# A change to a kernel

A Trainium2 kernel in raw Bass. Each change is traced through the code before it is run; then its result is given, and at the end why.

## The inputs

From the reference program:

~~~python
kernel_name = 'mk_macaron_d1_jaxref_r8_d90e26'
~~~

The reference program's inputs, by name, type and shape:

~~~text
L0_attn_resid_stream: float32 [4, 512, 128]
L0_attn_attn_mask: int32 [2, 256]
L0_attn_W_q: float32 [16, 128, 64]
L0_attn_W_k: float32 [16, 128, 64]
L0_attn_W_v: float32 [16, 128, 64]
L0_attn_W_o: float32 [16, 64, 128]
L0_attn_b_q: float32 [16, 64]
L0_attn_b_k: float32 [16, 64]
L0_attn_b_v: float32 [16, 64]
L0_attn_b_o: float32 [128]
L0_attn_ln_w: float32 [128]
L0_attn_ln_b: float32 [128]
L0_ffn_ln_g: float32 [128]
L0_ffn_ln_b: float32 [128]
L0_ffn_attn_w: float32 [128, 128]
L0_ffn_attn_b: float32 [128]
L0_ffn_gate_w: float32 [128, 8]
L0_ffn_w1: float32 [8, 128, 512]
L0_ffn_b1: float32 [8, 512]
L0_ffn_w2: float32 [8, 512, 128]
L0_ffn_b2: float32 [8, 128]
L0_ffn_next_w: float32 [128, 128]
L0_ffn_next_b: float32 [128]
~~~

## The kernel

This version passes the check below.

~~~python
from contextlib import ExitStack
import concourse.bass as bass
from concourse import mybir
ALU = mybir.AluOpType
ACT = mybir.ActivationFunctionType
F32 = mybir.dt.float32
F32R = mybir.dt.float32r
P = 128
EPS = 1e-5
NEG = -1e30
BIG = 3e38
def macaron_kernel(nc, resid, W_q, W_k, W_v, W_o, b_q, b_k, b_v, b_o, aln_w, aln_b,
                   ln_g, ln_b, attn_w, attn_b, w1, b1, w2, b2, next_w, next_b, out):
    B, S, D = resid.shape
    H, _, DH = W_q.shape
    E, _, DFF = w1.shape
    NT = B * S // P
    TB = S // P
    FC = DFF // P
    NP = H // 2
    MB = NT // E
    G = B * NP
    SCALE = DH ** -0.5
    CPP = 2 * TB
    assert D == P and 2 * DH == P and S == 512 and MB == 2 and TB == 4 and NP == 8
    PT_CHUNKS = [[(0, 0)], [(1, 0), (3, 384)], [(2, 0)]]
    PT_WIDTH = [512, 512, 256]
    PT_AT = [0, 512, 1024]
    PT_OF_KEY = {0: 0, 1: 512, 3: 896, 2: 1024}
    Q_AT = [0, 128, 384, 768]
    HW = 1280
    NW = 4
    C_LNG, C_LNB, C_ATTNB, C_NEXTB, C_ALNW, C_ALNB = range(6)
    C_B2 = 6
    C_B1 = C_B2 + E
    C_BQ = C_B1 + E * FC
    C_BK = C_BQ + NP
    NCONST = C_BK + NP
    PEELED = 5
    PAIRS_OF_SEQUENCES = ((0, 2), (1, 3))
    def misc(b, p, what):
        if isinstance(b, int) and b == 0 and p < 2:
            return 4 + 4 * p + ("k", "q", "v", "x").index(what)
        if p < 2:
            return b * 26 + (4 + 3 * p + ("k", "q", "v", "out").index(what))
        if p == 2:
            return b * 26 + (11 + ("out", "k", "q", "v").index(what))
        return b * 26 + (15 + 3 * (p - 3) + ("k", "q", "v").index(what))
    LAST_OUT = misc(B - 1, 6, "v")
    NORMS = [(b, which) for pair in PAIRS_OF_SEQUENCES for which in (0, 1) for b in pair]
    NORMS += [(0, 0), (2, 0), (0, 1), (2, 1), (1, 0), (1, 1), (3, 0), (3, 1)]
    LOOP_NORMS = len(NORMS)
    def norms_up_to(phase, b, which):
        if phase < 2:
            return NORMS.index((b, which), 8 * phase) + 1
        return LOOP_NORMS + 2 * b + which + 1
    with ExitStack() as ctx:
        def sb(name, shape, dt=F32):
            return ctx.enter_context(nc.sbuf_tensor(name, shape, dt))
        def sem(name):
            return ctx.enter_context(nc.semaphore(name))
        banks = [ctx.enter_context(nc.psum_tensor(f"bank{i}", [P, 512], F32)) for i in range(8)]
        ident = sb("ident", [P, P])
        mask = sb("mask", [P, S])
        const_rows = sb("const_rows", [NCONST, P])
        consts = sb("consts", [P, NCONST])
        half_pow = sb("half_pow", [P, TB])
        bv_row = sb("bv_row", [P, H * DH])
        bo_row = sb("bo_row", [P, D])
        wproj_hi = sb("wproj_hi", [P, 3, H * DH], F32R)
        wproj_lo = sb("wproj_lo", [P, 3, H * DH], F32R)
        wo = sb("wo", [P, NP, D])
        wattn = sb("wattn", [P, D])
        wnext = sb("wnext", [P, D])
        w1_sb = sb("w1_sb", [P, NW, DFF])
        w2_sb = sb("w2_sb", [P, NW, FC, D])
        x_res = sb("x_res", [P, NT, D])
        x_norm = sb("x_norm", [P, NT, D])
        x_norm2 = sb("x_norm2", [P, NT, D])
        stats = sb("stats", [P, 2, TB, 6])
        st_sum, st_diff, st_m2, st_mean, st_diff2, st_var4, st_var, st_rstd = (
            sb(f"st_{name}", [P, 2, TB]) for name in ("sum", "diff", "m2", "mean", "diff2", "var4", "var", "rstd"))
        xT = sb("xT", [P, B, S])
        x0T = sb("x0T", [P, B, S])
        xT_hi = sb("xT_hi", [P, B, S], F32R)
        xT_lo = sb("xT_lo", [P, B, S], F32R)
        xcur_hi = sb("xcur_hi", [P, S], F32R)
        xcur_lo = sb("xcur_lo", [P, S], F32R)
        oT = sb("oT", [P, 2, S])
        q_hi = sb("q_hi", [P, 2, S], F32R)
        q_lo = sb("q_lo", [P, 2, S], F32R)
        k_hi = sb("k_hi", [P, 2, S], F32R)
        k_lo = sb("k_lo", [P, 2, S], F32R)
        v_sb = sb("v_sb", [P, TB, H * DH])
        prob = sb("prob", [P, 2, 2, HW])
        probT = sb("probT", [P, 2, 2, HW])
        wproj = probT[:].rearrange("p a b c -> p (a b c)")[:, 0:3 * H * DH].rearrange("p (i c) -> p i c", i=3)
        hT = prob[:].rearrange("p a b c -> p (a b c)")[:, 0:2 * FC * MB * P].rearrange("p (a c t) -> p a c t", a=2, c=FC)
        yT = x_norm[:].rearrange("p (b t) d -> p b (t d)", b=B)
        neg_max = sb("neg_max", [P, 2, CPP])
        row_sum = sb("row_sum", [P, 2, CPP])
        row_rec = sb("row_rec", [P, 2, CPP])
        zT = sb("zT", [P, NP, S])
        x_in = sem("x_in")
        rows_in = sem("rows_in")
        bv_in = sem("bv_in")
        bo_in = sem("bo_in")
        bo_added = sem("bo_added")
        wproj_in = sem("wproj_in")
        wo_in = sem("wo_in")
        wdense_in = sem("wdense_in")
        expert_in = [sem(f"expert_in{i}") for i in range(NW)]
        pool_init = sem("pool_init")
        ident_ready = sem("ident_ready")
        mask_ready = sem("mask_ready")
        wsplit_hi = sem("wsplit_hi")
        wsplit_ready = sem("wsplit_ready")
        consts_T = sem("consts_T")
        consts_ready = sem("consts_ready")
        stats_done = sem("stats_done")
        norm_math = sem("norm_math")
        var_ready = sem("var_ready")
        rstd_ready = sem("rstd_ready")
        normed = sem("normed")
        nT_full = sem("nT_full")
        x0T_full = sem("x0T_full")
        nT_ready = sem("nT_ready")
        x0T_ready = sem("x0T_ready")
        attn_full = sem("attn_full")
        xattn_ready = sem("xattn_ready")
        h_full = sem("h_full")
        h_ready = sem("h_ready")
        y_full = sem("y_full")
        y_ready = sem("y_ready")
        next_full = sem("next_full")
        o_ready = sem("o_ready")
        oback_full = sem("oback_full")
        resid_done = sem("resid_done")
        out_done = sem("out_done")
        xin_full = sem("xin_full")
        xin_ready = sem("xin_ready")
        xhi_ready = sem("xhi_ready")
        xlo_ready = sem("xlo_ready")
        xcur_in = sem("xcur_in")
        misc_full = sem("misc_full")
        misc_free = sem("misc_free")
        qk_hi_ready = sem("qk_hi_ready")
        s_full = sem("s_full")
        s_masked = sem("s_masked")
        exp_done = sem("exp_done")
        rec_ready = sem("rec_ready")
        prob_ready = sem("prob_ready")
        pt_full = [sem("pt_full0"), sem("pt_full1")]
        pt_evac = [sem("pt_evac0"), sem("pt_evac1")]
        pv_done = sem("pv_done")
        z_ready = sem("z_ready")
        MISC = banks[0]
        SCORE = banks[1:5]
        PT = banks[5:7]
        ZT = banks[7]
        X0_BANK = [banks[1], banks[3]]
        N_BANK = [banks[2], banks[4]]
        H_BANK = [banks[5:7], (banks[0], banks[7])]
        Y_BANK = [banks[1], banks[2]]
        O_BANK = [banks[0], banks[7]]
        x_dram = resid.rearrange("b (t p) d -> p (b t) d", p=P)
        out_dram = out.rearrange("b (t p) d -> p (b t) d", p=P)
        def walk(eng, step):
            for p in range(PEELED):
                step(0, p)
            with eng.Fori(0, B - 1) as b:
                for p in range(PEELED, NP):
                    step(b, p)
                for p in range(PEELED):
                    step(b + 1, p)
            for p in range(PEELED, NP):
                step(B - 1, p)
        def first(b, p, n):
            return isinstance(b, int) and b * NP + p < n
        def last(b, p):
            return isinstance(b, int) and b == B - 1 and p == NP - 1
        def last_b(b):
            return isinstance(b, int) and b == B - 1
        def before(b, p, n):
            return (b, p - n) if p >= n else (b - 1, p - n + NP)
        block = ctx.enter_context(nc.Block())
        @block.sync
        def _(sp):
            for b in (0, 2, 1, 3):
                sp.dma_start(x_res[:, b * TB:(b + 1) * TB, :], x_dram[:, b * TB:(b + 1) * TB, :]).then_inc(x_in, 16)
            row = lambda v: v.rearrange("(a d) -> a d", d=P)
            for at, src in ((C_LNG, row(ln_g)), (C_LNB, row(ln_b)), (C_ATTNB, row(attn_b)), (C_NEXTB, row(next_b)),
                            (C_ALNW, row(aln_w)), (C_ALNB, row(aln_b)), (C_B2, b2),
                            (C_B1, b1.rearrange("e (c d) -> (e c) d", d=P)),
                            (C_BQ, b_q.rearrange("(j t) e -> j (t e)", t=2)),
                            (C_BK, b_k.rearrange("(j t) e -> j (t e)", t=2))):
                sp.dma_start(const_rows[at:at + src.shape[0], :], src).then_inc(rows_in, 16)
            sp.dma_start(wattn[:], attn_w).then_inc(wdense_in, 16)
            sp.dma_start(wnext[:], next_w).then_inc(wdense_in, 16)
            def load_expert(f, e):
                if f * E + e >= NW:
                    sp.wait_ge(y_full, f * E + e - NW + 1)
                sp.dma_start(w1_sb[:, e % NW, :], w1[e]).then_inc(expert_in[e % NW], 16)
                sp.dma_start(w2_sb[:, e % NW, :, :], w2[e].rearrange("(c p) d -> p c d", p=P)
                             ).then_inc(expert_in[e % NW], 16)
            for e in range(NW):
                load_expert(0, e)
            for i, w in enumerate((W_q, W_k, W_v)):
                sp.dma_start(wproj[:, i, :].rearrange("p (h e) -> p h e", h=H),
                             w.rearrange("h d e -> d h e")).then_inc(wproj_in, 16)
            sp.dma_start(wo[:], W_o.rearrange("(j t) e d -> (t e) j d", t=2)).then_inc(wo_in, 16)
            sp.dma_start(bv_row[:], b_v.rearrange("(a h) e -> a (h e)", a=1).broadcast_to([P, H * DH])
                         ).then_inc(bv_in, 16)
            sp.dma_start(bo_row[:], row(b_o).broadcast_to([P, D])).then_inc(bo_in, 16)
            for e in range(NW, E):
                load_expert(0, e)
            def stage_x(b):
                for dst, src in ((xcur_hi, xT_hi), (xcur_lo, xT_lo)):
                    sp.dma_start(dst[:].bitcast(F32), src[:, bass.ds(b, 1), :].rearrange("p a s -> p (a s)").bitcast(F32)
                                 ).then_inc(xcur_in, 16)
            sp.wait_ge(xhi_ready, 1)
            sp.wait_ge(xlo_ready, 1)
            stage_x(0)
            for e in range(NW):
                load_expert(1, e)
            sp.wait_ge(xlo_ready, B)
            with sp.Fori(1, B) as b:
                sp.wait_ge(misc_free, b * 26 + (misc(0, 5, "v") + 1 - 26))
                stage_x(b)
            for e in range(NW, E):
                load_expert(1, e)
            for n, b in enumerate((0, 2, 1, 3)):
                sp.wait_ge(resid_done, B + n + 1)
                sp.dma_start(out_dram[:, b * TB:(b + 1) * TB, :], x_res[:, b * TB:(b + 1) * TB, :]).then_inc(out_done, 16)
            sp.wait_ge(out_done, 16 * B)
        @block.gpsimd
        def _(pool):
            pool.memset(ident[:], 0.0).then_inc(pool_init, 1)
            pool.memset(mask[:], 0.0).then_inc(pool_init, 1)
            pool.memset(half_pow[:], -0.5).then_inc(pool_init, 1)
            pool.wait_ge(pool_init, 3)
            pool.affine_select(out=ident[:], in_=ident[:], compare_op=ALU.not_equal, fill=1.0, base=0,
                               pattern=[[-1, P]], channel_multiplier=1).then_inc(ident_ready, 1)
            tri = mask[:, S - P:S]
            pool.affine_select(out=tri, in_=tri, compare_op=ALU.is_ge, fill=NEG, base=0,
                               pattern=[[-1, P]], channel_multiplier=1).then_inc(mask_ready, 1)
            def rstd(n, par):
                pool.wait_ge(var_ready, n + 1)
                pool.tensor_tensor(st_rstd[:, par, :], st_var[:, par, :], half_pow[:], ALU.pow).then_inc(rstd_ready, 1)
            for n in range(8):
                rstd(n, n % 2)
            pool.wait_ge(wproj_in, 48)
            for i in range(3):
                pool.tensor_copy(wproj_hi[:, i, :], wproj[:, i, :]).then_inc(wsplit_hi, 1)
            for i in range(3):
                pool.wait_ge(wsplit_hi, i + 1)
                pool.tensor_tensor(wproj_lo[:, i, :], wproj[:, i, :], wproj_hi[:, i, :],
                                   ALU.subtract).then_inc(wsplit_ready, 1)
            for n in range(8, 12):
                rstd(n, n % 2)
            def add_bo(b):
                pool.wait_ge(normed, TB * norms_up_to(1, b, 0))
                for t in range(b * TB, (b + 1) * TB):
                    pool.tensor_tensor(x_res[:, t, :], x_res[:, t, :], bo_row[:], ALU.add).then_inc(bo_added, 1)
            pool.wait_ge(bo_in, 16)
            def divide(g, p, half):
                pool.wait_ge(rec_ready, g * 2 + (half + 1))
                for s in range(4 * half, 4 * half + 4):
                    qi, h = TB - 1 - s // 2, s % 2
                    chunk = prob[:, p % 2, h, Q_AT[qi]:Q_AT[qi] + P * (qi + 1)]
                    pool.tensor_tensor(chunk, chunk, row_rec[:, p % 2, s:s + 1].broadcast_to([P, P * (qi + 1)]),
                                       ALU.mult).then_inc(prob_ready, 1)
            def step(b, p):
                g = b * NP + p
                if not first(b, p, 1):
                    divide(g - 1, p + 1, 1)
                divide(g, p, 0)
                if isinstance(b, int) and b == 0 and p < 2:
                    rstd(12 + 2 * p, 0)
                    rstd(13 + 2 * p, 1)
                    add_bo(2 * p + 1)
                    add_bo(2 * p)
                if p in (2, 3) and not first(b, p, NP):
                    rstd(b * 2 + (LOOP_NORMS - 2 + p - 2), p - 2)
            walk(pool, step)
            divide(G - 1, NP - 1, 1)
            rstd(LOOP_NORMS + 2 * B - 2, 0)
            rstd(LOOP_NORMS + 2 * B - 1, 1)
        @block.scalar
        def _(act):
            def norm_affine(f, k):
                for j, b in enumerate(PAIRS_OF_SEQUENCES[k]):
                    act.wait_ge(nT_full, 4 * f + 2 * k + j + 1)
                    act.activation(xT[:, b, :], N_BANK[j][:], ACT.Identity, scale=consts[:, C_LNG:C_LNG + 1],
                                   bias=consts[:, C_LNB:C_LNB + 1]).then_inc(nT_ready, 1)
            def ffn(f):
                def hidden(e):
                    par = e % 2
                    for c in range(FC):
                        if c % 2 == 0:
                            act.wait_ge(h_full, ((f * E + e) * FC + c) // 2 + 1)
                        act.activation(hT[:, par, c, :], H_BANK[par][c // 2][:, (c % 2) * 256:(c % 2) * 256 + 256],
                                       ACT.Gelu, bias=consts[:, C_B1 + e * FC + c:C_B1 + e * FC + c + 1]
                                       ).then_inc(h_ready, 1)
                def output(e):
                    k, i = e // TB, e % TB
                    act.wait_ge(y_full, f * E + e + 1)
                    act.activation(yT[:, k:k + 3:2, i * P:(i + 1) * P],
                                   Y_BANK[e % 2][:, 0:MB * P].rearrange("p (m t) -> p m t", m=MB), ACT.Identity,
                                   bias=consts[:, C_B2 + e:C_B2 + e + 1]).then_inc(y_ready, 1)
                def experts(k):
                    hidden(TB * k)
                    for e in range(TB * k, TB * k + TB):
                        if e + 1 < TB * k + TB:
                            hidden(e + 1)
                        output(e)
                def last_gelu(k):
                    for j in range(2):
                        n = 4 * f + 2 * k + j
                        act.wait_ge(next_full, n + 1)
                        if n >= 2:
                            act.wait_ge(oback_full, n - 1)
                        act.activation(oT[:, j, :], O_BANK[j][:], ACT.Gelu,
                                       bias=consts[:, C_NEXTB:C_NEXTB + 1]).then_inc(o_ready, 1)
                if f == 0:
                    norm_affine(0, 0)
                experts(0)
                norm_affine(f, 1)
                last_gelu(0)
                experts(1)
                if f == 0:
                    for j, b in enumerate((0, 2)):
                        act.wait_ge(xin_ready, j + 1)
                        high(b)
                last_gelu(1)
            def high(b):
                act.copy(xT_hi[:, b, :], xT[:, b, :]).then_inc(xhi_ready, 1)
            act.wait_ge(consts_T, 1)
            act.copy(consts[:], banks[7][:, 0:NCONST]).then_inc(consts_ready, 1)
            act.wait_ge(consts_ready, 1)
            ffn(0)
            def qk_high(use, hi, par, col):
                act.wait_ge(misc_full, use + 1)
                act.activation(hi[:, par, :], MISC[:], ACT.Identity, bias=consts[:, col:col + 1]).then_inc(qk_hi_ready, 1)
            def exp_chunk(g, p, s):
                qi, h = TB - 1 - s // 2, s % 2
                act.wait_ge(s_masked, g * CPP + s + 1)
                chunk = prob[:, p % 2, h, Q_AT[qi]:Q_AT[qi] + P * (qi + 1)]
                act.activation(chunk, chunk, ACT.Exp, bias=neg_max[:, p % 2, s:s + 1], scale=-1.0,
                               accum_out=row_sum[:, p % 2, s:s + 1]).then_inc(exp_done, 1)
            def evac_pt(b, p, k):
                g = b * NP + p
                act.wait_ge(pt_full[1], g * 3 + k // 2 + 1)
                h, c = k // 3, k % 3
                act.copy(probT[:, p % 2, h, PT_AT[c]:PT_AT[c] + PT_WIDTH[c]], PT[1][:, 0:PT_WIDTH[c]]).then_inc(pt_evac[1], 1)
            def evac_z(b, p):
                act.wait_ge(pv_done, b * NP + p + 1)
                if p == 0 and not first(b, p, NP):
                    act.wait_ge(misc_full, misc(b, 2, "out") + 1)
                act.copy(zT[:, p, :], ZT[:]).then_inc(z_ready, 1)
            def step(b, p):
                g = b * NP + p
                nxt, par = (p + 1) % NP, (p + 1) % 2
                exp_chunk(g, p, 0)
                exp_chunk(g, p, 1)
                if not last(b, p):
                    qk_high(misc(b, p, "k"), k_hi, par, C_BK + nxt)
                exp_chunk(g, p, 2)
                exp_chunk(g, p, 3)
                if not first(b, p, 2):
                    evac_z(*before(b, p, 2))
                if not last(b, p):
                    qk_high(misc(b, p, "q"), q_hi, par, C_BQ + nxt)
                exp_chunk(g, p, 4)
                exp_chunk(g, p, 5)
                if not first(b, p, 1):
                    evac_pt(*before(b, p, 1), 1)
                    evac_pt(*before(b, p, 1), 3)
                exp_chunk(g, p, 6)
                exp_chunk(g, p, 7)
                if not first(b, p, 1):
                    evac_pt(*before(b, p, 1), 5)
                if isinstance(b, int) and b == 0 and p < 2:
                    act.wait_ge(misc_free, misc(0, p, "x") + 1)
                    high(2 * p + 1)
            qk_high(2, k_hi, 0, C_BK)
            qk_high(3, q_hi, 0, C_BQ)
            walk(act, step)
            evac_z(B - 1, NP - 2)
            for k in (1, 3, 5):
                evac_pt(B - 1, NP - 1, k)
            norm_affine(1, 0)
            evac_z(B - 1, NP - 1)
            ffn(1)
        @block.vector
        def _(dve):
            def tile(x, b, t):
                if isinstance(b, int):
                    return x[:, b * TB + t, :]
                return x[:, bass.ds(b * TB + t, 1), :].rearrange("p a d -> p (a d)")
            def norm_stats(n, par, b, src):
                for t in range(TB):
                    dve.bn_stats(stats[:, par, t, :], tile(src, b, t)).then_inc(stats_done, 1)
                dve.wait_ge(stats_done, n * TB + TB)
                mean_e, m2_e, mean_o, m2_o = (stats[:, par, :, k] for k in (1, 2, 4, 5))
                total, diff, m2, mean, diff2, var4, var = (
                    x[:, par, :] for x in (st_sum, st_diff, st_m2, st_mean, st_diff2, st_var4, st_var))
                dve.tensor_tensor(total, mean_e, mean_o, ALU.add).then_inc(norm_math, 1)
                dve.tensor_tensor(diff, mean_e, mean_o, ALU.subtract).then_inc(norm_math, 1)
                dve.tensor_tensor(m2, m2_e, m2_o, ALU.add).then_inc(norm_math, 1)
                dve.wait_ge(norm_math, n * 6 + 2)
                dve.tensor_tensor(diff2, diff, diff, ALU.mult).then_inc(norm_math, 1)
                dve.tensor_scalar(mean, total, 0.5, None, ALU.mult).then_inc(norm_math, 1)
                dve.wait_ge(norm_math, n * 6 + 4)
                dve.scalar_tensor_tensor(var4, m2, 4.0 / D, diff2, ALU.mult, ALU.add).then_inc(norm_math, 1)
                dve.wait_ge(norm_math, n * 6 + 6)
                dve.tensor_scalar(var, var4, 0.25, EPS, ALU.mult, ALU.add).then_inc(var_ready, 1)
            def norm_apply(n, par, b, src, dst):
                dve.wait_ge(rstd_ready, n + 1)
                for t in range(TB):
                    dve.tensor_scalar(tile(dst, b, t), tile(src, b, t), st_mean[:, par, t:t + 1],
                                      st_rstd[:, par, t:t + 1], ALU.subtract, ALU.mult).then_inc(normed, 1)
            def norm_pair(n, pair):
                for j in range(2):
                    norm_stats(n + j, j, pair[j], x_res)
                for j in range(2):
                    norm_apply(n + j, j, pair[j], x_res, x_norm)
                    dve.wait_ge(normed, TB * (n + j + 1))
                    norm_stats(n + 2 + j, j, pair[j], x_norm)
                for j in range(2):
                    norm_apply(n + 2 + j, j, pair[j], x_norm, x_norm2)
            def front(f, k):
                for j, b in enumerate(PAIRS_OF_SEQUENCES[k]):
                    dve.wait_ge(x0T_full, 4 * f + 2 * k + j + 1)
                    dve.tensor_scalar(x0T[:, b, :], X0_BANK[j][:], consts[:, C_ATTNB:C_ATTNB + 1], None,
                                      ALU.add).then_inc(x0T_ready, 1)
            def front_add(f, k):
                for j, b in enumerate(PAIRS_OF_SEQUENCES[k]):
                    dve.wait_ge(attn_full, 4 * f + 2 * k + j + 1)
                    dve.wait_ge(x0T_ready, 4 * f + 2 * k + j + 1)
                    dve.tensor_tensor(x0T[:, b, :], N_BANK[j][:], x0T[:, b, :], ALU.add).then_inc(xattn_ready, 1)
            def residual(f, k):
                for j, b in enumerate(PAIRS_OF_SEQUENCES[k]):
                    dve.wait_ge(oback_full, 4 * f + 2 * k + j + 1)
                    tiles = x_res[:, b * TB:(b + 1) * TB, :].rearrange("p t d -> p (t d)")
                    dve.scalar_tensor_tensor(tiles, O_BANK[j][:], 0.5, tiles, ALU.mult, ALU.add).then_inc(resid_done, 1)
            def x_affine(b, bank):
                return dve.tensor_scalar(xT[:, b, :], bank[:], consts[:, C_ALNW:C_ALNW + 1],
                                         consts[:, C_ALNB:C_ALNB + 1], ALU.mult, ALU.add)
            def x_low(b, n):
                dve.wait_ge(xhi_ready, n)
                dve.tensor_tensor(xT_lo[:, b, :], xT[:, b, :], xT_hi[:, b, :], ALU.subtract).then_inc(xlo_ready, 1)
            dve.wait_ge(x_in, 16 * B)
            norm_pair(0, (0, 2))
            dve.wait_ge(consts_ready, 1)
            front(0, 0)
            front_add(0, 0)
            norm_pair(4, (1, 3))
            front(0, 1)
            front_add(0, 1)
            residual(0, 0)
            dve.wait_ge(resid_done, 2)
            norm_pair(8, (0, 2))
            for j, b in enumerate((0, 2)):
                dve.wait_ge(xin_full, j + 1)
                x_affine(b, banks[3 + j]).then_inc(xin_ready, 1)
            for j, b in enumerate((0, 2)):
                x_low(b, j + 1)
            residual(0, 1)
            dve.wait_ge(resid_done, B)
            dve.wait_ge(bv_in, 16)
            dve.wait_ge(mask_ready, 1)
            chunks_wanted = dve.alloc_register("chunks_wanted")
            dve.reg_mov(chunks_wanted, PEELED * CPP + 1)
            def evac_v(t, half, use):
                dve.wait_ge(misc_full, use + 1)
                cols = slice(half * 512, half * 512 + 512)
                dve.tensor_tensor(v_sb[:, t, cols], MISC[:], bv_row[:, cols], ALU.add).then_inc(misc_free, 1)
            def qk_low(count, lo, hi, par, col):
                dve.wait_ge(qk_hi_ready, count)
                dve.scalar_tensor_tensor(lo[:, par, :], MISC[:], consts[:, col:col + 1], hi[:, par, :],
                                         ALU.add, ALU.subtract).then_inc(misc_free, 1)
            def mask_max(b, p, s, *also):
                g = b * NP + p
                qi, h = TB - 1 - s // 2, s % 2
                w = P * (qi + 1)
                wanted = g * CPP + s + 1 if isinstance(g, int) else dve.snap(chunks_wanted)
                for other in also:
                    dve.wait_ge(*other)
                dve.wait_ge(s_full, wanted)
                if not isinstance(g, int):
                    dve.reg_add(chunks_wanted, chunks_wanted, 1)
                dve.tensor_tensor_reduce(prob[:, p % 2, h, Q_AT[qi]:Q_AT[qi] + w], SCORE[s % 4][:, 0:w],
                                         mask[:, S - w:S], -SCALE, BIG, ALU.add, ALU.min,
                                         neg_max[:, p % 2, s:s + 1]).then_inc(s_masked, 1)
            def reciprocals(g, p, half):
                dve.wait_ge(exp_done, g * CPP + (4 * half + 4))
                cols = slice(4 * half, 4 * half + 4)
                dve.reciprocal(row_rec[:, p % 2, cols], row_sum[:, p % 2, cols]).then_inc(rec_ready, 1)
            def evac_pt(b, p, k):
                g = b * NP + p
                dve.wait_ge(pt_full[0], g * 3 + k // 2 + 1)
                h, c = k // 3, k % 3
                dve.tensor_copy(probT[:, p % 2, h, PT_AT[c]:PT_AT[c] + PT_WIDTH[c]], PT[0][:, 0:PT_WIDTH[c]]
                                ).then_inc(pt_evac[0], 1)
            def add_out(b, half, use):
                dve.wait_ge(misc_full, use + 1)
                tiles = x_res[:, bass.ds(b * TB + half * 2, 2), :].rearrange("p t d -> p (t d)")
                dve.tensor_tensor(tiles, MISC[:, 0:2 * P], tiles, ALU.add).then_inc(misc_free, 1)
            def step(b, p):
                g = b * NP + p
                nxt, par = (p + 1) % NP, (p + 1) % 2
                if first(b, p, 3) and p == 2:
                    dve.wait_ge(bo_added, NT)
                peeled_start = isinstance(b, int) and b == 0 and p < 2
                norms = not first(b, p, NP)
                n = b * 2 + (LOOP_NORMS - 2)
                if norms and p == 2:
                    add_out(b - 1, 1, misc(b, 2, "out"))
                mask_max(b, p, 0)
                mask_max(b, p, 1)
                if not first(b, p, 1):
                    reciprocals(g - 1, par, 1)
                if not last(b, p):
                    qk_low(g * 2 + 3, k_lo, k_hi, par, C_BK + nxt)
                mask_max(b, p, 2)
                mask_max(b, p, 3)
                reciprocals(g, p % 2, 0)
                if not last(b, p):
                    qk_low(g * 2 + 4, q_lo, q_hi, par, C_BQ + nxt)
                if peeled_start:
                    norm_stats(12 + 2 * p, 0, 2 * p + 1, x_res)
                mask_max(b, p, 4)
                mask_max(b, p, 5)
                if not first(b, p, 1):
                    evac_pt(*before(b, p, 1), 0)
                if not (last_b(b) and p >= 6):
                    half, t = (1, p - 2) if 2 <= p <= 5 else (0, (p - 6) % NP)
                    evac_v(t, half, misc(b, p, "v"))
                if not first(b, p, 1):
                    evac_pt(*before(b, p, 1), 2)
                if peeled_start:
                    norm_apply(12 + 2 * p, 0, 2 * p + 1, x_res, x_norm)
                    dve.wait_ge(normed, TB * (13 + 2 * p))
                    norm_stats(13 + 2 * p, 1, 2 * p + 1, x_norm)
                if norms and p == 3:
                    norm_apply(n, 0, b - 1, x_res, x_norm)
                mask_max(b, p, 6, *[(normed, n * TB + TB)] * (norms and p == 3))
                mask_max(b, p, 7)
                if not first(b, p, 1):
                    evac_pt(*before(b, p, 1), 4)
                if peeled_start:
                    norm_apply(13 + 2 * p, 1, 2 * p + 1, x_norm, x_norm2)
                    dve.wait_ge(misc_full, misc(0, p, "x") + 1)
                    x_affine(2 * p + 1, MISC).then_inc(misc_free, 1)
                    x_low(2 * p + 1, 3 + p)
                if norms and p == 1:
                    add_out(b - 1, 0, misc(b, 1, "out"))
                if norms and p == 2:
                    norm_stats(n, 0, b - 1, x_res)
                if norms and p == 3:
                    norm_stats(n + 1, 1, b - 1, x_norm)
                if norms and p == 4:
                    norm_apply(n + 1, 1, b - 1, x_norm, x_norm2)
            for t in range(2):
                evac_v(t, 0, t)
            qk_low(1, k_lo, k_hi, 0, C_BK)
            qk_low(2, q_lo, q_hi, 0, C_BQ)
            walk(dve, step)
            reciprocals(G - 1, (NP - 1) % 2, 1)
            for k in (0, 2, 4):
                evac_pt(B - 1, NP - 1, k)
            front(1, 0)
            front_add(1, 0)
            for half in range(2):
                add_out(B - 1, half, LAST_OUT + half)
            dve.wait_ge(misc_free, LAST_OUT + 2)
            n = LOOP_NORMS + 2 * B - 2
            norm_stats(n, 0, B - 1, x_res)
            norm_apply(n, 0, B - 1, x_res, x_norm)
            dve.wait_ge(normed, n * TB + TB)
            norm_stats(n + 1, 1, B - 1, x_norm)
            norm_apply(n + 1, 1, B - 1, x_norm, x_norm2)
            front(1, 1)
            front_add(1, 1)
            residual(1, 0)
            residual(1, 1)
        @block.tensor
        def _(pe):
            def split_matmul(out_ap, hi_w, lo_w, hi_x, lo_x):
                pe.matmul(out_ap, lo_w, hi_x, start=True, stop=False)
                pe.matmul(out_ap, hi_w, lo_x, start=False, stop=False)
                return pe.matmul(out_ap, hi_w, hi_x, start=False, stop=True)
            def transpose_tiles(bank, src):
                for t in range(TB):
                    ins = pe.transpose(bank[:, t * P:(t + 1) * P], src(t), ident[:])
                return ins
            def front_transposes(f, k):
                pair = PAIRS_OF_SEQUENCES[k]
                if k == 1:
                    pe.wait_ge(y_ready, f * E + TB)
                for which, bank, full in ((0, X0_BANK, x0T_full), (1, N_BANK, nT_full)):
                    src = (x_norm, x_norm2)[which]
                    for j, b in enumerate(pair):
                        pe.wait_ge(normed, TB * norms_up_to(2 * f, b, which))
                        transpose_tiles(bank[j], lambda t: src[:, b * TB + t, :]).then_inc(full, 1)
            def attn_dense(f, k):
                for j, b in enumerate(PAIRS_OF_SEQUENCES[k]):
                    pe.wait_ge(nT_ready, 4 * f + 2 * k + j + 1)
                    pe.matmul(N_BANK[j][:], wattn[:], xT[:, b, :], start=True, stop=True).then_inc(attn_full, 1)
            def hidden(f, e):
                par, k, i = e % 2, e // TB, e % TB
                pe.wait_ge(expert_in[e % NW], 32 * (f * E // NW + e // NW + 1))
                x_e = x0T[:, k:k + 3:2, i * P:(i + 1) * P]
                for c in range(FC):
                    ins = pe.matmul(H_BANK[par][c // 2][:, (c % 2) * 256:(c % 2) * 256 + 256].rearrange(
                        "p (m t) -> p m t", m=MB), w1_sb[:, e % NW, c * P:(c + 1) * P], x_e, start=True, stop=True)
                    if c % 2 == 1:
                        ins.then_inc(h_full, 1)
            def output(f, e):
                par = e % 2
                if e % TB >= 2:
                    pe.wait_ge(y_ready, f * E + e - 1)
                for c in range(FC):
                    pe.wait_ge(h_ready, (f * E + e) * FC + c + 1)
                    ins = pe.matmul(Y_BANK[par][:, 0:MB * P], w2_sb[:, e % NW, c, :], hT[:, par, c, :],
                                    start=(c == 0), stop=(c == FC - 1))
                ins.then_inc(y_full, 1)
            def experts(f, k):
                pe.wait_ge(xattn_ready, 4 * f + 2 * k + 2)
                hidden(f, TB * k)
                for e in range(TB * k, TB * k + TB):
                    if e + 1 < TB * k + TB:
                        if k == 1 and e == TB:
                            pe.wait_ge(resid_done, 4 * f + 2)
                        if f == 1 and e == 0:
                            pe.wait_ge(misc_free, LAST_OUT + 2)
                        hidden(f, e + 1)
                    output(f, e)
            def next_dense(f, k):
                pe.wait_ge(y_ready, f * E + TB * k + TB)
                for j, b in enumerate(PAIRS_OF_SEQUENCES[k]):
                    pe.matmul(O_BANK[j][:], wnext[:], yT[:, b, :], start=True, stop=True).then_inc(next_full, 1)
            def back(f, k):
                for j in range(2):
                    pe.wait_ge(o_ready, 4 * f + 2 * k + j + 1)
                    transpose_tiles(O_BANK[j], lambda t: oT[:, j, t * P:(t + 1) * P]).then_inc(oback_full, 1)
            def ffn_from_experts(f):
                experts(f, 0)
                front_transposes(f, 1)
                next_dense(f, 0)
                attn_dense(f, 1)
                back(f, 0)
                experts(f, 1)
            pe.wait_ge(ident_ready, 1)
            pe.wait_ge(rows_in, 16 * 10)
            pe.transpose(banks[7][:, 0:NCONST], const_rows[:], ident[0:NCONST, 0:NCONST]).then_inc(consts_T, 1)
            pe.wait_ge(consts_ready, 1)
            front_transposes(0, 0)
            pe.wait_ge(wdense_in, 32)
            attn_dense(0, 0)
            ffn_from_experts(0)
            for j, b in enumerate((0, 2)):
                pe.wait_ge(normed, TB * norms_up_to(1, b, 1))
                transpose_tiles(banks[3 + j], lambda t: x_norm2[:, b * TB + t, :]).then_inc(xin_full, 1)
            next_dense(0, 1)
            back(0, 1)
            def project_v(t, half, use):
                if use > 0 if isinstance(use, int) else True:
                    pe.wait_ge(misc_free, use)
                cols = slice(half * 512, half * 512 + 512)
                rows = slice(t * P, (t + 1) * P)
                split_matmul(MISC[:], xcur_hi[:, rows], xcur_lo[:, rows],
                             wproj_hi[:, 2, cols], wproj_lo[:, 2, cols]).then_inc(misc_full, 1)
            def project_qk(b, p, which, use):
                pe.wait_ge(misc_free, use)
                cols = slice(p * P, (p + 1) * P)
                x_hi, x_lo = (x[:, bass.ds(b, 1), :].rearrange("p a s -> p (a s)") for x in (xT_hi, xT_lo))
                split_matmul(MISC[:], wproj_hi[:, which, cols], wproj_lo[:, which, cols],
                             x_hi, x_lo).then_inc(misc_full, 1)
            def scores(b, p, qi):
                g = b * NP + p
                s = 2 * (TB - 1 - qi)
                if not (first(b, p, 1) and s < 4):
                    pe.wait_ge(s_masked, g * CPP + (s - 2))
                w = max(P * (qi + 1), 256)
                q = slice(qi * P, (qi + 1) * P)
                for n, (a, c) in enumerate(((q_lo, k_hi), (q_hi, k_lo), (q_hi, k_hi))):
                    for h in range(2):
                        rows = slice(h * DH, (h + 1) * DH)
                        ins = pe.matmul(SCORE[(s + h) % 4][:, 0:w], a[rows, p % 2, q], c[rows, p % 2, 0:w],
                                        start=(n == 0), stop=(n == 2))
                        if n == 2:
                            ins.then_inc(s_full, 1)
            def transposes(b, p, k):
                g = b * NP + p
                h, c = k // 3, k % 3
                pe.wait_ge(prob_ready, g * CPP + (7 if h == 0 else 8))
                if not (first(b, p, 1) and k < 2):
                    pe.wait_ge(pt_evac[k % 2], g * 3 + k // 2)
                for key, at in PT_CHUNKS[c]:
                    for qi in range(key, TB):
                        ins = pe.transpose(PT[k % 2][:, at + (qi - key) * P:at + (qi - key + 1) * P],
                                           prob[:, p % 2, h, Q_AT[qi] + key * P:Q_AT[qi] + (key + 1) * P], ident[:])
                ins.then_inc(pt_full[k % 2], 1)
            def times_v(b, p):
                g = b * NP + p
                for e in range(2):
                    pe.wait_ge(pt_evac[e], g * 3 + 3)
                if isinstance(g, int) and g > 0:
                    pe.wait_ge(z_ready, g)
                for key in range(TB):
                    w = S - key * P
                    for h in range(2):
                        cols = slice(p * P + h * DH, p * P + (h + 1) * DH)
                        ins = pe.matmul(ZT[h * DH:(h + 1) * DH, key * P:S], v_sb[:, key, cols],
                                        probT[:, p % 2, h, PT_OF_KEY[key]:PT_OF_KEY[key] + w],
                                        start=(key == 0), stop=(key == TB - 1))
                ins.then_inc(pv_done, 1)
            def out_proj(b, half, use):
                pe.wait_ge(misc_free, use)
                if half == 0:
                    pe.wait_ge(z_ready, b * NP + NP)
                for t in range(2):
                    tokens = slice((2 * half + t) * P, (2 * half + t + 1) * P)
                    for p in range(NP):
                        ins = pe.matmul(MISC[:, t * P:(t + 1) * P], zT[:, p, tokens], wo[:, p, :],
                                        start=(p == 0), stop=(p == NP - 1))
                ins.then_inc(misc_full, 1)
            def step(b, p):
                nb, nxt = (b, p + 1) if p + 1 < NP else (b + 1, 0)
                for k in range(2):
                    use = 2 + k if first(b, p, 1) else misc(*before(b, p, 1), "kq"[k])
                    pe.wait_ge(misc_free, use + 1)
                if p == 2 and not first(b, p, NP):
                    out_proj(b - 1, 1, misc(b, p, "out"))
                scores(b, p, 3)
                if not last(b, p):
                    project_qk(nb, nxt, 1, misc(b, p, "k"))
                scores(b, p, 2)
                if not first(b, p, 2):
                    times_v(*before(b, p, 2))
                if not last(b, p):
                    project_qk(nb, nxt, 0, misc(b, p, "q"))
                scores(b, p, 1)
                if not first(b, p, 1):
                    transposes(*before(b, p, 1), 0)
                    transposes(*before(b, p, 1), 1)
                if not (last_b(b) and p >= 6):
                    if p == 6:
                        pe.wait_ge(xcur_in, b * 32 + 64)
                    half, t = (1, p - 2) if 2 <= p <= 5 else (0, (p - 6) % NP)
                    project_v(t, half, misc(b, p, "v"))
                if not first(b, p, 1):
                    transposes(*before(b, p, 1), 2)
                    transposes(*before(b, p, 1), 3)
                if p == 1 and not first(b, p, NP):
                    out_proj(b - 1, 0, misc(b, p, "out"))
                scores(b, p, 0)
                if not first(b, p, 1):
                    transposes(*before(b, p, 1), 4)
                    transposes(*before(b, p, 1), 5)
                if isinstance(b, int) and b == 0 and p < 2:
                    pe.wait_ge(normed, TB * norms_up_to(1, 2 * p + 1, 1))
                    pe.wait_ge(misc_free, misc(0, p, "x"))
                    transpose_tiles(MISC, lambda t: x_norm2[:, (2 * p + 1) * TB + t, :]).then_inc(misc_full, 1)
            pe.wait_ge(wsplit_ready, 3)
            pe.wait_ge(xcur_in, 32)
            pe.wait_ge(resid_done, B - 1)
            for t in range(2):
                project_v(t, 0, t)
            pe.wait_ge(wo_in, 16)
            project_qk(0, 0, 1, 2)
            project_qk(0, 0, 0, 3)
            walk(pe, step)
            times_v(B - 1, NP - 2)
            for k in range(6):
                transposes(B - 1, NP - 1, k)
            front_transposes(1, 0)
            times_v(B - 1, NP - 1)
            out_proj(B - 1, 0, LAST_OUT)
            attn_dense(1, 0)
            out_proj(B - 1, 1, LAST_OUT + 1)
            ffn_from_experts(1)
            next_dense(1, 1)
            back(1, 1)
_INS = ['L0_attn_resid_stream', 'L0_attn_W_q', 'L0_attn_W_k', 'L0_attn_W_v', 'L0_attn_W_o', 'L0_attn_b_q',
        'L0_attn_b_k', 'L0_attn_b_v', 'L0_attn_b_o', 'L0_attn_ln_w', 'L0_attn_ln_b', 'L0_ffn_ln_g', 'L0_ffn_ln_b',
        'L0_ffn_attn_w', 'L0_ffn_attn_b', 'L0_ffn_w1', 'L0_ffn_b1', 'L0_ffn_w2', 'L0_ffn_b2', 'L0_ffn_next_w',
        'L0_ffn_next_b']
def kernel(**inputs):
    import numpy as _np
    import concourse.bacc as _bacc
    from concourse import mybir as _mybir
    from concourse.bass_utils import run_bass_kernel_spmd as _run
    nc = _bacc.Bacc("TRN2", target_bir_lowering=False, num_devices=1)
    arrays, args = {}, []
    for name in _INS:
        a = _np.ascontiguousarray(inputs[name])
        arrays[f"in_{name}"] = a
        args.append(nc.dram_tensor(f"in_{name}", a.shape, _mybir.dt.from_np(a.dtype), kind="ExternalInput").ap())
    shape = inputs['L0_attn_resid_stream'].shape
    args.append(nc.dram_tensor("out_x", shape, _mybir.dt.float32, kind="ExternalOutput").ap())
    macaron_kernel(nc, *args)
    r = _run(nc, [arrays], core_ids=[0])
    return r.results[0]["out_x"]
~~~

## The check

Each version is built for the chip and then run in the instruction-level simulator with its race detector on. The run must end, and the outputs must be finite and agree with the reference within bounds. A version can fail by a data race, a semaphore race, a deadlock, NaN or inf, wrong values, a read of memory that it has not written, or a refusal by the build. The simulator fills memory that was never written with NaN and refuses most reads of bytes that still belong to an earlier tile.

## Change 1, to the kernel above

~~~diff
--- before.py
+++ after.py
@@ -361,25 +361,27 @@
             def step(b, p):
                 g = b * NP + p
                 nxt, par = (p + 1) % NP, (p + 1) % 2
+                before_1 = not first(b, p, 1)
+                if not last(b, p):
+                    qk_high(misc(b, p, "k"), k_hi, par, C_BK + nxt)
                 exp_chunk(g, p, 0)
                 exp_chunk(g, p, 1)
+                exp_chunk(g, p, 2)
                 if not last(b, p):
-                    qk_high(misc(b, p, "k"), k_hi, par, C_BK + nxt)
-                exp_chunk(g, p, 2)
+                    qk_high(misc(b, p, "q"), q_hi, par, C_BQ + nxt)
+                if before_1:
+                    evac_pt(*before(b, p, 1), 1)
                 exp_chunk(g, p, 3)
+                if before_1:
+                    evac_pt(*before(b, p, 1), 3)
                 if not first(b, p, 2):
                     evac_z(*before(b, p, 2))
-                if not last(b, p):
-                    qk_high(misc(b, p, "q"), q_hi, par, C_BQ + nxt)
                 exp_chunk(g, p, 4)
                 exp_chunk(g, p, 5)
-                if not first(b, p, 1):
-                    evac_pt(*before(b, p, 1), 1)
-                    evac_pt(*before(b, p, 1), 3)
+                if before_1:
+                    evac_pt(*before(b, p, 1), 5)
                 exp_chunk(g, p, 6)
                 exp_chunk(g, p, 7)
-                if not first(b, p, 1):
-                    evac_pt(*before(b, p, 1), 5)
                 if isinstance(b, int) and b == 0 and p < 2:
                     act.wait_ge(misc_free, misc(0, p, "x") + 1)
                     high(2 * p + 1)
@@ -515,39 +517,49 @@
                 peeled_start = isinstance(b, int) and b == 0 and p < 2
                 norms = not first(b, p, NP)
                 n = b * 2 + (LOOP_NORMS - 2)
+                before_1 = not first(b, p, 1)
+                if norms and p == 3:
+                    norm_apply(n, 0, b - 1, x_res, x_norm)
+                if before_1:
+                    reciprocals(g - 1, par, 1)
                 if norms and p == 2:
                     add_out(b - 1, 1, misc(b, 2, "out"))
                 mask_max(b, p, 0)
                 mask_max(b, p, 1)
-                if not first(b, p, 1):
-                    reciprocals(g - 1, par, 1)
                 if not last(b, p):
                     qk_low(g * 2 + 3, k_lo, k_hi, par, C_BK + nxt)
                 mask_max(b, p, 2)
                 mask_max(b, p, 3)
-                reciprocals(g, p % 2, 0)
-                if not last(b, p):
-                    qk_low(g * 2 + 4, q_lo, q_hi, par, C_BQ + nxt)
                 if peeled_start:
                     norm_stats(12 + 2 * p, 0, 2 * p + 1, x_res)
                 mask_max(b, p, 4)
                 mask_max(b, p, 5)
-                if not first(b, p, 1):
+                if before_1:
                     evac_pt(*before(b, p, 1), 0)
-                if not (last_b(b) and p >= 6):
-                    half, t = (1, p - 2) if 2 <= p <= 5 else (0, (p - 6) % NP)
-                    evac_v(t, half, misc(b, p, "v"))
-                if not first(b, p, 1):
+                if not last(b, p):
+                    qk_low(g * 2 + 4, q_lo, q_hi, par, C_BQ + nxt)
+                if before_1:
                     evac_pt(*before(b, p, 1), 2)
                 if peeled_start:
                     norm_apply(12 + 2 * p, 0, 2 * p + 1, x_res, x_norm)
                     dve.wait_ge(normed, TB * (13 + 2 * p))
                     norm_stats(13 + 2 * p, 1, 2 * p + 1, x_norm)
+                also = []
+                if norms and p == 2:
+                    also = [(misc_free, misc(b, 2, "out") + 1)]
                 if norms and p == 3:
-                    norm_apply(n, 0, b - 1, x_res, x_norm)
-                mask_max(b, p, 6, *[(normed, n * TB + TB)] * (norms and p == 3))
+                    also = [(normed, n * TB + TB)]
+                mask_max(b, p, 6, *also)
+                reciprocals(g, p % 2, 0)
                 mask_max(b, p, 7)
-                if not first(b, p, 1):
+                if norms and p == 4:
+                    norm_apply(n + 1, 1, b - 1, x_norm, x_norm2)
+                if norms and p == 2:
+                    norm_stats(n, 0, b - 1, x_res)
+                if not (last_b(b) and p >= 6):
+                    half, t = (1, p - 2) if 2 <= p <= 5 else (0, (p - 6) % NP)
+                    evac_v(t, half, misc(b, p, "v"))
+                if before_1:
                     evac_pt(*before(b, p, 1), 4)
                 if peeled_start:
                     norm_apply(13 + 2 * p, 1, 2 * p + 1, x_norm, x_norm2)
@@ -556,12 +568,8 @@
                     x_low(2 * p + 1, 3 + p)
                 if norms and p == 1:
                     add_out(b - 1, 0, misc(b, 1, "out"))
-                if norms and p == 2:
-                    norm_stats(n, 0, b - 1, x_res)
                 if norms and p == 3:
                     norm_stats(n + 1, 1, b - 1, x_norm)
-                if norms and p == 4:
-                    norm_apply(n + 1, 1, b - 1, x_norm, x_norm2)
             for t in range(2):
                 evac_v(t, 0, t)
             qk_low(1, k_lo, k_hi, 0, C_BK)
@@ -732,34 +740,35 @@
                 for k in range(2):
                     use = 2 + k if first(b, p, 1) else misc(*before(b, p, 1), "kq"[k])
                     pe.wait_ge(misc_free, use + 1)
+                before_1 = not first(b, p, 1)
+                scores(b, p, 3)
                 if p == 2 and not first(b, p, NP):
                     out_proj(b - 1, 1, misc(b, p, "out"))
-                scores(b, p, 3)
+                scores(b, p, 2)
                 if not last(b, p):
                     project_qk(nb, nxt, 1, misc(b, p, "k"))
-                scores(b, p, 2)
                 if not first(b, p, 2):
                     times_v(*before(b, p, 2))
+                scores(b, p, 1)
                 if not last(b, p):
                     project_qk(nb, nxt, 0, misc(b, p, "q"))
-                scores(b, p, 1)
-                if not first(b, p, 1):
+                if before_1:
                     transposes(*before(b, p, 1), 0)
                     transposes(*before(b, p, 1), 1)
+                scores(b, p, 0)
+                if before_1:
+                    transposes(*before(b, p, 1), 2)
+                    transposes(*before(b, p, 1), 3)
                 if not (last_b(b) and p >= 6):
                     if p == 6:
                         pe.wait_ge(xcur_in, b * 32 + 64)
                     half, t = (1, p - 2) if 2 <= p <= 5 else (0, (p - 6) % NP)
                     project_v(t, half, misc(b, p, "v"))
-                if not first(b, p, 1):
-                    transposes(*before(b, p, 1), 2)
-                    transposes(*before(b, p, 1), 3)
+                if before_1:
+                    transposes(*before(b, p, 1), 4)
+                    transposes(*before(b, p, 1), 5)
                 if p == 1 and not first(b, p, NP):
                     out_proj(b - 1, 0, misc(b, p, "out"))
-                scores(b, p, 0)
-                if not first(b, p, 1):
-                    transposes(*before(b, p, 1), 4)
-                    transposes(*before(b, p, 1), 5)
                 if isinstance(b, int) and b == 0 and p < 2:
                     pe.wait_ge(normed, TB * norms_up_to(1, 2 * p + 1, 1))
                     pe.wait_ge(misc_free, misc(0, p, "x"))
~~~

### Trace

1. Inventory, in the diff's order.
 - Scalar `step`: `qk_high` for k moves to the front and q's moves after `exp_chunk` 2. `evac_pt` 1, 3 and 5 move earlier, and `evac_z` moves behind q's high part. Touched: MISC, PT[1], ZT, `qk_hi_ready`, `pt_evac[1]`, `z_ready`, `exp_done`.
 - Vector `step`, first hunk: `norm_apply(n, 0, ...)` for p == 3 and `reciprocals(g - 1, par, 1)` move to the front. `reciprocals(g, p % 2, 0)` moves from after `mask_max` 3 to between `mask_max` 6 and 7. `qk_low` for q and `evac_v` move later. `also` gains a `misc_free` wait at p == 2. p == 4's `norm_apply` and p == 2's `norm_stats` move up behind `mask_max` 7. Touched: `row_rec`, `rec_ready`, `normed`, `misc_free`, x_res, x_norm.
 - Vector, second hunk: the old places of those two norm calls are removed.
 - Tensor `step`: all `scores` calls move earlier. `out_proj` half 1 comes after `scores` 3, project k after `scores` 2, q after `scores` 1, and `transposes` and `out_proj` half 0 move later. Touched: MISC, SCORE, PT, `s_full`, `pt_full`, `misc_full`.
 - The gpsimd block has no hunk.

2. Scalar hunk: ZT reuse. Inside the Fori loop, `times_v` skips its `z_ready` wait because `isinstance(g, int)` is false. Does moving `evac_z` behind `qk_high` for q leave ZT unprotected? `times_v` of g-2 waits `pt_evac[1] >= (g-2)*3+3`, which is `evac_pt(..., 5)` in scalar step g-1. That call stands after `evac_z` of g-3 in the same step, and the ScalarE queue is strict FIFO by the Trainium skill's PSUM page. The increment therefore follows that evacuation, and `pe.wait_ge(pt_evac[e], g * 3 + 3)` closes it.

3. Scalar hunk: does `qk_high` at the front block? It waits for `misc_full` of k. The tensor engine reaches project k after `scores` 3, `out_proj` at p == 2, and `scores` 2, whose wait is `s_masked >= 8g`, met by the vector engine's previous step. Project k needs `misc_free` of the preceding use, which is `evac_v` (or the x or out use) of the previous step. Nothing in that list needs the scalar engine's step g, so there is no cycle.

4. Vector hunk: `reciprocals(g - 1, par, 1)` at the front waits `exp_done >= 8(g-1)+8`, the last exp of the scalar engine's previous step. Its overwritten columns of `row_rec` were last read by `divide(g-3, ..., 1)`, which precedes `transposes` of g-3 and their vector evacuation in step g-2. Closed by `pe.wait_ge(prob_ready, ...)` and `dve.wait_ge(pt_full[0], ...)`.

5. Vector hunk: `reciprocals(g, p % 2, 0)` now comes after `mask_max` 6. It feeds `rec_ready`. Its consumer in gpsimd is `divide(g, p, 0)`, opening with `pool.wait_ge(rec_ready, g * 2 + (half + 1))`, that is 2g+1. Which vector waits between the old place and the new one depend on gpsimd work behind that divide?

6. Those between are `mask_max` 4 and 5, `evac_pt` 0 and 2, `qk_low`, and, under `if peeled_start:`, `norm_apply(12 + 2 * p, 0, 2 * p + 1, x_res, x_norm)`. The last begins with `dve.wait_ge(rstd_ready, n + 1)`. At b = 0, p = 0 that is `rstd_ready >= 13`.

7. Count `rstd_ready` increments in gpsimd. `for n in range(8): rstd(n, n % 2)` gives 8, and `for n in range(8, 12)` gives 12. The thirteenth is `rstd(12 + 2 * p, 0)` inside gpsimd `step(0, 0)`. In that step `first(b, p, 1)` is true, so `divide(g - 1, ...)` is skipped, and `divide(g, p, 0)` is called before the `if isinstance(b, int) and b == 0 and p < 2:` block holding the rstd call.

8. `divide(0, 0, 0)` waits `rec_ready >= 1`. Who can raise `rec_ready` to 1? Only `reciprocals`. At g = 0, `before_1` is false, so the front call is skipped, and the first call is `reciprocals(0, 0, 0)`, now placed after `mask_max(b, p, 6, *also)`. Nothing before `walk(dve, step)` calls it: only `evac_v` and `qk_low` stand there.

9. The circle at b = 0, p = 0:
 - The vector engine stands at `wait_ge(rstd_ready, 13)` in `norm_apply(12, ...)`, with `reciprocals(0, 0, 0)` behind it in program order.
 - Gpsimd stands at `wait_ge(rec_ready, 1)` in `divide(0, 0, 0)`, with `rstd(12, 0)` behind it in program order.
 Each engine has its own instruction stream, by the Trainium skill's architecture page, and neither stream can pass its own wait. In the old order the reciprocal came before `norm_stats(12)`, so `rec_ready` reached 1 first.

10. Can the streams arrive there, or is something stopped sooner? For the vector engine, `mask_max` 0 to 5 need `s_full` up to 6. The tensor engine issues `scores` 3, 2 and 1 at g = 0; `scores` 1 waits `s_masked >= 2`, met by the first two masks. `qk_low` for k and q need `qk_high`, which follow projects whose MISC turns are freed in order. Scalar `exp_chunk` 0, 1 and 2 have masked chunks ready. So the vector engine arrives at `norm_apply(12)`. Gpsimd arrives after its setup and the 12 earlier rstds. No timing choice changes either order.

11. Could the same pattern also arise in the loop's norms? At p == 3 the front `norm_apply(n, ...)` needs `rstd(n)` from gpsimd's step 2, behind `divide(g2, 2, 0)`. That needs the reciprocal from vector step 2, already issued, so it holds. At p == 4 the `norm_apply(n + 1, ...)` needs gpsimd's step 3, whose divide is fed by vector step 3; it holds too. The fault is confined to the peeled start, p = 0 first.

12. Remaining places, briefly. Tensor hunk MISC order at p == 2 is out, k, q, v, and at p == 1 is k, q, v, out, agreeing with `misc`. `transposes` 2 and 3 wait on evacuations that stand ahead in both engines. The new `misc_free >= misc(b, 2, "out") + 1` wait is met by `add_out` at the front of the same vector step.

13. Weighing: one fault, certain on every schedule. The vector engine and gpsimd wait on each other through `rstd_ready` 13 and `rec_ready` 1 in the first peeled step, before any output is stored. No data race or wrong value was found earlier on that path. The forecast is a hang.

Verdict before the run: it deadlocks (chance of passing: 2 in 100).

### Result

The version deadlocked.

~~~text
DeadlockException: Deadlock detected!
simulate(): machine quiescent with 41 timeline(s) still parked — deadlock:
  core 0 I-112: parked on SemWait { wait: SyncWait { sync_type: semaphore, id: 142, ant_name: Some("xlo_ready"), wait_mode: sem_ge_imm, wait_value: Some(4), wait_reg: None }, receive_overhead_ns: 0 }
  core 0 I-1722: parked on SemWait { wait: SyncWait { sync_type: semaphore, id: 122, ant_name: Some("rstd_ready"), wait_mode: sem_ge_imm, wait_value: Some(13), wait_reg: None }, receive_overhead_ns: 7 }
  core 0 I-202: parked on SemWait { wait: SyncWait { sync_type: semaphore, id: 150, ant_name: Some("rec_ready"), wait_mode: sem_ge_imm, wait_value: Some(1), wait_reg: None }, receive_overhead_ns: 35 }
[cut]
~~~

## Trying a fix

Step 9 found it: I-1722's `rstd_ready` 13 is the vector engine's wait, I-202's `rec_ready` 1 is gpsimd's; I-112's `xlo_ready` 4 likely follows. The list is cut. Both peeled steps need their reciprocal before the first `norm_apply`; other steps can keep the new place.

~~~diff
--- before.py
+++ after.py
@@ -542,4 +542,5 @@
                     evac_pt(*before(b, p, 1), 2)
                 if peeled_start:
+                    reciprocals(g, p % 2, 0)
                     norm_apply(12 + 2 * p, 0, 2 * p + 1, x_res, x_norm)
                     dve.wait_ge(normed, TB * (13 + 2 * p))
@@ -551,5 +552,6 @@
                     also = [(normed, n * TB + TB)]
                 mask_max(b, p, 6, *also)
-                reciprocals(g, p % 2, 0)
+                if not peeled_start:
+                    reciprocals(g, p % 2, 0)
                 mask_max(b, p, 7)
                 if norms and p == 4:
~~~

In both peeled steps gpsimd now receives `rec_ready` 2g+1 before the vector engine waits for `rstd_ready` 13 or 15. The earlier call needs `exp_done` 8g+4; at p = 1 that stands behind `evac_pt` 1, fed by the front reciprocal, so no new circle forms. Each step still issues two reciprocals, so counts hold. The remaining risk is a race in the reordered steady loop, which the hang hid; MISC, ZT and `v_sb` orders recount correctly. Chance of passing: 88 in 100.

The patched version passed the check.

The pass confirms that the circle is gone; the patched version was not run on a chip. It cures the fault and gives up the place behind `mask_max` 6 in the two `peeled_start` steps; the call there still stands later than in the first kernel. The try's "both peeled steps" means these two: `PEELED` is 5, and the other peeled steps keep the new place. "Both peeled steps need" is too strong: gpsimd's `rstd(12 + 2 * p, 0)` ahead of `divide(g, p, 0)` would also break the circle. "Each step still issues two reciprocals" is false at g = 0, which issues one.

## Why change 1 failed

The deciding rule comes from the code: each wait precedes, in its own stream, the increment that the other needs. Before the change, `reciprocals(g, p % 2, 0)` stood ahead of `norm_stats(12 + 2 * p, ...)` and of the apply, which protected both `peeled_start` steps. A chip would likely hang too (not run); the Trainium skill's page "Debugging Trainium Hangs" lists unsatisfiable semaphore waits as a cause.

The trace in hindsight. Step 9 decided it, on the counts of steps 7 and 8.

Step 3 is false where it says project k needs the preceding use, "`evac_v` (or the x or out use) of the previous step". At p == 2 `misc` gives out 11 and k 12 (plus 26b), so from b = 1 on the preceding use is `out_proj` half 1, freed by `add_out` in the same vector step. The absence of a scalar dependence still holds.

Step 1 is false where it says that `transposes` move later in the tensor hunk: 0 and 1 keep their place, 2 and 3 pass behind `scores` 0 but ahead of `project_v`, and 4 and 5 now precede `out_proj` half 0.

Step 6's list leaves out `mask_max` 6 and the `norm_stats` calls, and step 8's "only `evac_v` and `qk_low`" overlooks the norm, front and residual calls earlier in the vector stream. None of these calls `reciprocals` or waits on gpsimd work behind the divide, so the verdict is untouched.

The result settles step 10's question whether both streams reach the circle: they do. The patched version's pass, with the loop norms unchanged, agrees with step 11 that the fault lies in the peeled start. No step rested on left-out lines.

To carry over. When a change moves a producer such as `reciprocals` later on one engine, list every wait it now stands behind, and check that the engine meeting those waits does not first wait, earlier in its own stream, for the moved producer, directly or through other engines; do this separately for peeled steps with extra work.
